# A change to a kernel

A Trainium2 kernel in raw Bass. Each change is traced through the code before it is run; then its result is given, and at the end why.

## The inputs

The reference program's inputs, by name, type and shape:

~~~text
x: float32 [32, 128, 256]
ctx_1024: float32 [32, 128, 256]
g_xattn: float32 [1]
g_ffn: float32 [1]
L0_xattn_wq_w: float32 [256, 256]
L0_xattn_wq_b: float32 [256]
L0_xattn_wk_w: float32 [256, 256]
L0_xattn_wk_b: float32 [256]
L0_xattn_wv_w: float32 [256, 256]
L0_xattn_wv_b: float32 [256]
L0_xattn_dense_w: float32 [256, 256]
L0_xattn_dense_b: float32 [256]
L0_ffn_router_w: float32 [256, 14]
L0_ffn_w1: float32 [14, 256, 512]
L0_ffn_b1: float32 [14, 512]
L0_ffn_w2: float32 [14, 512, 256]
L0_ffn_b2: float32 [14, 256]
~~~

## The kernel

This version passes the check below. Parts that the changes do not touch are left out, as marked.

~~~python
from contextlib import ExitStack
import numpy as np
import concourse.bass as bass
from concourse import mybir
P = 128
B = 32
D = 256
DC = D // P
H = 16
DH = D // H
HQ = 4
QUADS = H // HQ
VP = 3
VW = VP * DH + 1
E = 14
F = 512
FC = F // P
TOK = B * P
# ... lines 19 to 21 left out
IDLE_ROWS = (SLOTS - TOK // P) * P
ROW = 2 * D
NEG = -1.0e9
# ... lines 25 to 31 stand in the diff
I32 = mybir.dt.int32
ALU = mybir.AluOpType
ACT = mybir.ActivationFunctionType
AX_X = mybir.AxisListType.X
CONST_COLS = {}
def build_constants():
# ... lines 38 to 40 left out
    blocks = {
        "ident": (p == j),
# ... lines 43 to 52 left out
    at = 0
# ... lines 54 to 57 left out
class Batch:
# ... lines 59 to 61 left out
        self.slot = k % 4
        self.par = k % 2
        self.round = i + k // 4
        self.static = isinstance(i, int)
    def ok(self, last=B - 1):
        return not self.static or 0 <= self.n <= last
    def back(self, k):
        return Batch(self.i, self.k - k)
def wait(eng, sem, value):
    if isinstance(value, int) and value <= 0:
        return
    eng.wait_ge(sem, value)
def run_steps(eng, step, deepest=7):
    first = -(-deepest // 4)
    for t in range(4 * first):
        step(Batch(0, t))
    with eng.Fori(first, B // 4) as i:
        for j in range(4):
            step(Batch(i, j))
    for t in range(B, B + deepest):
        step(Batch(B // 4, t - B))
def flamingo_kernel(nc, x, ctxt, gates, wq, wk, wv, wd, bqk, bv, bd, rw, w1, w2, b12, consts, out):
    token_rows = nc.dram_tensor("token_rows", [TOK + P, ROW], F32, kind="Internal").ap()
    token_names = nc.dram_tensor("token_names", [NAMES, 2], I32, kind="Internal").ap()
    x_view = x.rearrange("b s d -> s b d")
    out_rows = out.rearrange("b s d -> (b s) d")
    with ExitStack() as ctx:
        def sb(name, shape, dt=F32):
            return ctx.enter_context(nc.sbuf_tensor(name, shape, dt))
        def sem(name):
            return ctx.enter_context(nc.semaphore(name))
# ... lines 93 to 95 left out
        def const(name):
            a, b = CONST_COLS[name]
            return C[:, a:b]
        ident = const("ident")
        ident_bf = sb("ident_bf", [P, P], BF16)
        causal_bf = sb("causal_bf", [P, HQ, P], BF16)
        before_bf = sb("before_bf", [P, P], BF16)
        ones_bf = sb("ones_bf", [P, P], BF16)
        select_bf = sb("select_bf", [P, E, P], BF16)
        bias_parts = sb("bias_parts", [P, F + D], BF16)
        rows = sb("rows", [P, 4, ROW])
        gate_raw = sb("gate_raw", [P, 2])
        gate = sb("gate", [P, 2])
        half = sb("half", [P, 1])
        logits = sb("logits", [P, 4, E])
        onehot = sb("onehot", [P, 2, E], BF16)
        pair_seen = sb("pair_seen", [P, E], BF16)
        seen = sb("seen", [P, E], BF16)
        route_max = sb("route_max", [P, 2])
        route_eq = sb("route_eq", [P, 2, E])
        route_order = sb("route_order", [P, 2, E])
        route_pick = sb("route_pick", [P, 2])
        shifted = sb("shifted", [P, 2, E])
# ... lines 119 to 125 stand in the diff
        name = sb("name", [P, 4, 2], I32)
        stats = sb("stats", [P, 4, 6])
        moments = sb("moments", [P, 4, 2])
        rstd = sb("rstd", [P, 4, 2])
        stats2 = sb("stats2", [P, 4, 6])
        moments2 = sb("moments2", [P, 4, 2])
        rstd2 = sb("rstd2", [P, 4, 2])
        negmax = sb("negmax", [P, 2, H])
        rsum = sb("rsum", [P, H])
        ARENA = 14900
        arena = sb("arena", [P, ARENA])
# ... lines 137 to 141 left out
        wq_sb = part(DC * D).rearrange("p (c n) -> p c n", c=DC)
        wk_sb = part(DC * D).rearrange("p (c n) -> p c n", c=DC)
        wv_sb = part(DC * D).rearrange("p (c n) -> p c n", c=DC)
        wd_sb = part(DC * D).rearrange("p (c n) -> p c n", c=DC)
        rw_sb = part(DC * E).rearrange("p (c n) -> p c n", c=DC)
        bqk_sb = part(2 * DC)
        bv_sb = part(DC)
        resid_bias = part(D)
        x_in = part(4 * D).rearrange("p (r d) -> p r d", r=4)
        c_in = part(4 * D).rearrange("p (r c s) -> p r c s", r=4, c=DC)
        x_biased = part(4 * D).rearrange("p (r d) -> p r d", r=4)
        xn = part(2 * D).rearrange("p (r d) -> p r d", r=2)
        xh_t = part(2 * 2 * D).rearrange("p (r c s) -> p r c s", r=2, c=4)
        q_t = part(2 * D).rearrange("p (r c s) -> p r c s", r=2, c=DC)
        k_t = part(D).rearrange("p (c s) -> p c s", c=DC)
# ... lines 157 to 161 left out
        probs = part(QUADS * HQ * P).rearrange("p (q v k) -> p q v k", q=QUADS, v=HQ)
# ... lines 163 to 165 left out
        attn_t = part(D)
# ... lines 167 to 192 left out
        bank = [ctx.enter_context(nc.psum_tensor(f"bank{k}", [P, 512], F32)) for k in range(8)]
# ... lines 194 to 199 left out
        x_loaded = [sem(f"x_loaded{r}") for r in range(4)]
# ... lines 201 to 210 left out
        stats_done = sem("stats_done")
        moments_ready = sem("moments_ready")
        rstd_step = sem("rstd_step")
        xn_ready = sem("xn_ready")
        x_used = sem("x_used")
# ... lines 216 to 222 stand in the diff
        v_split_step = sem("v_split_step")
        values_ready = sem("values_ready")
        probs_high_ready = sem("probs_high_ready")
        rstd_ready = sem("rstd_ready")
# ... lines 227 to 237 stand in the diff
        rsum_ready = sem("rsum_ready")
        token_written = sem("token_written")
# ... lines 240 to 247 stand in the diff
        moments2_ready = sem("moments2_ready")
        rstd2_step = sem("rstd2_step")
        h_ready = sem("h_ready")
        route_step = sem("route_step")
        shifted_ready = sem("shifted_ready")
        onehot_ready = sem("onehot_ready")
        exp_logits_ready = sem("exp_logits_ready")
        rank_masked = sem("rank_masked")
        pos_summed = sem("pos_summed")
        seen_ready = sem("seen_ready")
        pos_ready = sem("pos_ready")
        row_stored = [sem(f"row_stored{r}") for r in range(4)]
        name_stored = [sem(f"name_stored{r}") for r in range(4)]
# ... lines 261 to 263 left out
        vector_waits = sem("vector_waits")
# ... lines 265 to 281 left out
        def _(sp):
            sp.dma_start(C[:, :], consts).then_inc(consts_loaded, 16)
            def hold(sem_, value):
                wait(sp, sem_, value)
                if not isinstance(value, int):
                    sp.sem_inc(load_waits, 1)
            def load(b):
                hold(x_used, b.n - 3)
                hold(xn_ready, b.n - 3)
                sp.dma_start(x_in[:, b.slot, :], x_view[:, bass.ds(b.n, 1), :]
                             .rearrange("s b d -> s (b d)")).then_inc(x_loaded[b.slot], 16)
                hold(v_done, b.n - 3)
                sp.dma_start(c_in[:, b.slot, :, :].rearrange("p c s -> p (c s)"),
                             ctxt[:, bass.ds(b.n, 1), :].rearrange("p b n -> p (b n)")
                             ).then_inc(c_loaded[b.slot], 16)
            def store(b):
# ... lines 298 to 304 stand in the diff
                    load(t)
# ... lines 306 to 312 stand in the diff
            def load_names(r, s):
                row = sp.value_load(slot_rows[0:1, bass.ds(s, 1)], min_val=0, max_val=NAMES - P)
                sp.dma_start(slot_names[:, bass.ds(s, 1), :].rearrange("p s o -> p (s o)"), token_names[bass.ds(row, P), :]
# ... lines 316 to 318 left out
            with sp.Fori(1, SLOTS // R) as i:
                for k in range(R):
                    hold(names_loaded[k], i * 16)
                    load_names(k, i * R + k)
        @block.gpsimd
        def _(pool):
# ... lines 325 to 334 left out
            pool.dma_start(token_rows[TOK:TOK + P, :], rows[:, 3, :]).then_inc(idle_written, 16)
# ... lines 336 to 349 left out
            link(pool.tensor_tensor(bias_rest, bias_rest, bias_mid, ALU.subtract))
# ... lines 351 to 356 left out
            def hold(sem_, value):
                wait(pool, sem_, value)
                if not isinstance(value, int):
                    pool.sem_inc(pool_waits, 1)
            def inverse_std(b, var, rs, counter, done_):
                pool.tensor_scalar(rs[:, b.slot, 0:1], var, EPS, None, ALU.add).then_inc(counter, 1)
# ... lines 363 to 369 stand in the diff
                    raw, rest = (w.rearrange("p (h w) -> p h w", h=H) for w in (v_raw, v_rest))
# ... lines 371 to 376 stand in the diff
                    pool.tensor_copy(part_of(1), rest).then_inc(v_split_step, 1)
                    hold(v_split_step, a2.n * 3 + 3)
                    pool.tensor_tensor(part_of(2), rest, part_of(1), ALU.subtract).then_inc(values_ready, 1)
                if a.ok():
                    hold(x_loaded[a.slot], (a.round + 1) * 16)
# ... lines 382 to 407 stand in the diff
                            k_masked[:, a1.par, ch, :, :],
                            k_t[:, ch, :].rearrange("p (o s) -> p o s", o=1).to_broadcast([P, HQ, P]),
# ... lines 410 to 416 stand in the diff
            def fetch(r, s, rnd):
                hold(names_loaded[r], rnd * 16 + 16)
                pool.tensor_copy(fetch_idx[:, r:r + 1], slot_names[:, bass.ds(s, 1), 0]).then_inc(fetch_named, 1)
                hold(fetch_named, s + 1)
                pool.indirect_dma_start(
                    out=g_rows[:, r, :], out_offset=None, in_=token_rows,
                    in_offset=bass.IndirectOffsetOnAxis(ap=fetch_idx[:, r:r + 1], axis=0)
                ).then_inc(rows_fetched[r], 16)
            def store(r, s):
                hold(idx_ready, s + 1)
                hold(out_ready, s + 1)
                pool.indirect_dma_start(
# ... lines 429 to 442 left out
        def _(act):
            act.dma_start(gate_raw[:, :], gates.to_broadcast([P, 2])).then_inc(small_loaded, 16)
            act.dma_start(bqk_sb, bqk).then_inc(small_loaded, 16)
            act.dma_start(bv_sb, bv).then_inc(small_loaded, 16)
            act.dma_start(bd_rep, bd.to_broadcast([P, D])).then_inc(small_loaded, 16)
            for e in range(E):
                act.dma_start(W1[:, e, :, :].rearrange("p c n -> p (c n)"), w1[e]).then_inc(experts_loaded, 16)
                act.dma_start(W2[:, e, :, :].rearrange("p c n -> p (c n)"), w2[e]).then_inc(experts_loaded, 16)
# ... lines 451 to 499 stand in the diff
                act.activation(hid[:, k, :], hid_bank[k][:, :], ACT.Gelu).then_inc(hid_ready, 1)
            with act.Fori(0, SLOTS // R) as i:
# ... lines 502 to 504 left out
        def _(dve):
            dve.wait_ge(consts_loaded, 16)
            dve.tensor_copy(ident_bf[:, :], ident)
            dve.tensor_copy(causal_bf[:, :, :], const("causal").rearrange("p (o k) -> p o k", o=1)
                            .to_broadcast([P, HQ, P]))
            dve.tensor_copy(before_bf[:, :], const("before"))
            dve.tensor_copy(select_bf[:, :, :], const("select").rearrange("p (e o) -> p e o", o=1)
                            .to_broadcast([P, E, P])).then_inc(consts_cast, 1)
# ... lines 513 to 516 left out
            dve.tensor_tensor(resid_bias, bank[7][:, 0:D], bd_rep, ALU.add).then_inc(bv_spread, 1)
            dve.wait_ge(bv_spread, 2)
            dve.wait_ge(tanh_done, 1)
            dve.tensor_scalar(resid_bias, resid_bias, gate[:, 0:1], None, ALU.mult).then_inc(resid_bias_ready, 1)
            dve.tensor_scalar(wd_sb, wd_sb, gate[:, 0:1], None, ALU.mult).then_inc(wd_scaled, 1)
            def step(t):
                a, a1, b, c, d, e, f = t, t.back(1), t.back(2), t.back(3), t.back(4), t.back(5), t.back(6)
                routes = e.ok() and e.par == 1
                def maxima(q):
                    dve.wait_ge(scores_ready, b.n * 4 + (q + 1))
                    dve.tensor_reduce(negmax[:, b.par, q * HQ:(q + 1) * HQ],
                                      bank[q][:, :].rearrange("p (v k) -> p v k", v=HQ),
                                      axis=AX_X, op=ALU.max, negate=True).then_inc(max_ready, 1)
# ... lines 530 to 542 stand in the diff
                    dve.wait_ge(rsum_ready, n.n * 2 + (hf + 1))
                    dve.wait_ge(av_half_read, n.n * 2 + (hf + 1))
                    ins = dve.tensor_tensor(attn.rearrange("p (h w) -> p h w", h=H)[:, 8 * hf:8 * hf + 8, :], raw,
                                            rsum[:, 8 * hf:8 * hf + 8].rearrange("p (h o) -> p h o", o=1)
                                            .to_broadcast([P, 8, DH]), ALU.mult)
                    if hf == 1:
                        ins.then_inc(attn_ready, 1)
                def normed(n, dst, src, mom, rs, ready, signal):
# ... lines 551 to 638 stand in the diff
                    dve.tensor_tensor(route_eq[:, :, :], pair, top, ALU.is_equal).then_inc(route_step, 1)
                    dve.tensor_tensor(shifted[:, :, :], pair, top, ALU.subtract).then_inc(shifted_ready, 2)
                    dve.wait_ge(route_step, base + 2)
                    dve.tensor_tensor(route_order[:, :, :], route_eq[:, :, :],
                                      const("first").rearrange("p (o e) -> p o e", o=1).to_broadcast([P, 2, E]),
                                      ALU.mult).then_inc(route_step, 1)
                    dve.wait_ge(route_step, base + 3)
                    dve.tensor_reduce(route_pick[:, :], route_order[:, :, :], axis=AX_X,
                                      op=ALU.max).then_inc(route_step, 1)
                    dve.wait_ge(route_step, base + 4)
# ... lines 649 to 657 stand in the diff
            def link(ins):
                done[0] += 1
                ins.then_inc(table_step, 1)
                dve.wait_ge(table_step, done[0])
            def over_e(ap, n):
                return ap.rearrange("p (s o) -> p s o", o=1).to_broadcast([P, n, E])
            def over_s(ap):
                return ap.rearrange("p (o e) -> p o e", o=1).to_broadcast([P, SLOTS, E])
            dve.wait_ge(counts_done, 1)
            dve.memset(t_one, 1.0)
            link(dve.tensor_copy(t_cnt, bank[7][:, 0:E]))
            link(dve.tensor_tensor(t_cmp, t_cnt.rearrange("p (e o) -> p e o", o=1).to_broadcast([P, E, B]),
# ... lines 670 to 673 left out
            link(dve.tensor_tensor(t_a, over_s(t_cum), over_e(const("slot"), SLOTS), ALU.is_le))
# ... lines 675 to 677 left out
            link(dve.tensor_tensor(t_c, const("slot"), t_c, ALU.subtract))
# ... lines 679 to 684 left out
            def up(r, s):
                dve.wait_ge(gx_transposed, s + 1)
                dve.tensor_copy(g_xt[:, r, :, :].rearrange("p c s -> p (c s)"), bank[3][:, 0:D]).then_inc(gx_ready, 1)
            def down(r, s):
                dve.wait_ge(hid_transposed, s + 1)
                dve.tensor_copy(hid_t[:, r, :, :].rearrange("p c s -> p (c s)"), bank[4][:, :]).then_inc(hid_t_ready, 1)
            def result(r, s, rnd):
                wait(dve, out_stored[r], rnd * 16)
# ... lines 693 to 696 left out
                dve.scalar_tensor_tensor(g_out[:, r, :], bank[5][:, 0:D], g_name[:, r, 1:2].bitcast(F32),
                                         g_rows[:, r, D:2 * D], ALU.mult, ALU.add).then_inc(out_ready, 1)
# ... lines 699 to 713 left out
        def _(pe):
            pe.wait_ge(attn_w_loaded, 16 * 5)
            pe.wait_ge(bv_spread, 1)
            for ch in range(DC):
                ins = pe.matmul(bank[7][:, 0:D], bv_rep[:, ch, :], wd_sb[:, ch, :], start=(ch == 0), stop=(ch == DC - 1))
            ins.then_inc(out_bias_done, 1)
            pe.wait_ge(resid_bias_ready, 1)
# ... lines 721 to 727 stand in the diff
                        wait(pe, probs_ready, b.n * 4 + (q - 3))
                        pe.matmul(bank[q][:, :], ident_bf[:, :], causal_bf[:, :, :].rearrange("p v k -> p (v k)"),
                                  start=True, stop=False)
                    for r in range(2):
                        q = 2 * ch + r
                        g = slice(64 * r, 64 * r + 64)
                        pe.matmul(bank[q][:, :], q_t[g, b.par, ch, :],
                                  k_masked[g, b.par, ch, :, :].rearrange("p v k -> p (v k)"),
                                  start=False, stop=True).then_inc(scores_ready, 1)
# ... lines 737 to 743 stand in the diff
                    for v in range(HQ):
                        h = q * HQ + v
                        at = (h % 8) * VW
                        for o in range(2):
                            ins = pe.matmul(bank[7][:, at:at + VW], probs_t[:, q % 2, o, v, :],
# ... lines 749 to 754 stand in the diff
                    attend(c, 3)
                if b.ok():
# ... lines 757 to 773 stand in the diff
                            ins = pe.transpose(bank[6][:, ch * P:(ch + 1) * P], xn[:, a1.par, ch * P:(ch + 1) * P], ident)
                    if d.ok():
                        pe.wait_ge(h_ready, d.n + 1)
                        for ch in range(DC):
# ... lines 778 to 796 stand in the diff
                                src = xh_t[:, t.par, ch, :] if k == 0 else c_in[:, a1.slot, ch, :]
                                ins = pe.matmul(bank[6][:, at:at + P], w[:, ch, half_ * P:(half_ + 1) * P], src,
# ... lines 799 to 837 stand in the diff
            pe.wait_ge(seen_ready, B)
            pe.matmul(bank[7][:, 0:E], ones_bf[:, :], seen[:, :], start=True, stop=True).then_inc(counts_done, 1)
            pe.wait_ge(tables_ready, 1)
            pe.wait_ge(experts_loaded, 16 * 2 * E)
            def up_in(r, s, rnd):
# ... lines 843 to 845 left out
                for ch in range(DC):
                    ins = pe.transpose(bank[3][:, ch * P:(ch + 1) * P], g_rows[:, r, ch * P:(ch + 1) * P], ident)
# ... lines 848 to 930 left out
~~~

## The check

Each version is built for the chip and then run in the instruction-level simulator with its race detector on. The run must end, and the outputs must be finite and agree with the reference within bounds. A version can fail by a data race, a semaphore race, a deadlock, NaN or inf, wrong values, a read of memory that it has not written, or a refusal by the build. The simulator fills memory that was never written with NaN and refuses most reads of bytes that still belong to an earlier tile.

## Change 1, to the kernel above

~~~diff
--- before.py
+++ after.py
@@ -25,7 +25,8 @@
 EPS = 1e-5
 NO_TOKEN = TOK
 NAMES = E * REGION + IDLE_ROWS
-RANK = D + 16
+LOGIT = D
+RANK = LOGIT + 16
 F32 = mybir.dt.float32
 BF16 = mybir.dt.bfloat16
 F16 = mybir.dt.float16
@@ -119,7 +120,6 @@
         exp_logits = sb("exp_logits", [P, 2, E])
         exp_sum = sb("exp_sum", [P, 2])
         exp_inv = sb("exp_inv", [P, 2])
-        rank = sb("rank", [P, 2, E])
         rank_at = sb("rank_at", [P, 2, E])
         pos_f = sb("pos_f", [P, 2])
         pos = sb("pos", [P, 4], I32)
@@ -216,7 +216,6 @@
         xh_transposed = sem("xh_transposed")
         xh_ready = sem("xh_ready")
         qk_done = sem("qk_done")
-        qk_ready = sem("qk_ready")
         k_masked_ready = sem("k_masked_ready")
         v_done = sem("v_done")
         v_raw_ready = sem("v_raw_ready")
@@ -227,11 +226,11 @@
         rstd2_ready = sem("rstd2_ready")
         av_half_read = sem("av_half_read")
         attn_raw_step = sem("attn_raw_step")
-        logits_ready = sem("logits_ready")
-        rank_ready = sem("rank_ready")
         scores_ready = sem("scores_ready")
         max_ready = sem("max_ready")
         probs_ready = sem("probs_ready")
+        q_ready = sem("q_ready")
+        k_ready = sem("k_ready")
         probs_transposed = sem("probs_transposed")
         probs_t_ready = sem("probs_t_ready")
         av_done = sem("av_done")
@@ -240,8 +239,8 @@
         weight_ready = sem("weight_ready")
         wd_scaled = sem("wd_scaled")
         attn_ready = sem("attn_ready")
-        attn_transposed = sem("attn_transposed")
-        attn_t_ready = sem("attn_t_ready")
+        mixed_done = sem("mixed_done")
+        mixed_ready = sem("mixed_ready")
         dense_done = sem("dense_done")
         x2_ready = sem("x2_ready")
         stats2_done = sem("stats2_done")
@@ -298,7 +297,7 @@
                 hold(h_ready, b.n + 1)
                 sp.dma_start(token_rows[bass.ds(b.n * P, P), :], rows[:, b.slot, :]).then_inc(row_stored[b.slot], 16)
             def step(t):
-                b = t.back(8)
+                b = t.back(6)
                 if b.ok():
                     store(b)
                 if t.ok():
@@ -306,7 +305,7 @@
                 if t.static and t.n == 0:
                     for dst, src in ((wq_sb, wq), (wk_sb, wk), (wv_sb, wv), (wd_sb, wd), (rw_sb, rw)):
                         sp.dma_start(dst, src).then_inc(attn_w_loaded, 16)
-            run_steps(sp, step, deepest=8)
+            run_steps(sp, step)
             for r in range(4):
                 hold(name_stored[r], 16 * (B // 4) + 16)
             hold(tables_ready, 1)
@@ -363,7 +362,7 @@
                 hold(counter, b.n + 1)
                 pool.tensor_tensor(rs[:, b.slot, 1:2], rs[:, b.slot, 0:1], half[:, :], ALU.pow).then_inc(done_, 1)
             def step(t):
-                a, a1, a2, c, f = t, t.back(1), t.back(2), t.back(3), t.back(7)
+                a, a1, a2, d, g = t, t.back(1), t.back(2), t.back(4), t.back(7)
                 if a2.ok():
                     def part_of(k):
                         return values[:, a2.par, :, k * DH:(k + 1) * DH]
@@ -371,6 +370,10 @@
                     hold(v_raw_ready, a2.n + 1)
                     hold(av_done, a2.n * 4 - 4)
                     pool.tensor_copy(part_of(0), raw).then_inc(v_split_step, 1)
+                if d.ok():
+                    hold(moments2_ready, d.n + 1)
+                    inverse_std(d, moments2[:, d.slot, 1:2], rstd2, rstd2_step, rstd2_ready)
+                if a2.ok():
                     hold(v_split_step, a2.n * 3 + 1)
                     pool.tensor_tensor(rest, raw, part_of(0), ALU.subtract).then_inc(v_split_step, 1)
                     hold(v_split_step, a2.n * 3 + 2)
@@ -382,26 +385,23 @@
                     hold(x2_ready, a.n - 3)
                     pool.tensor_tensor(x_biased[:, a.slot, :], x_in[:, a.slot, :], resid_bias,
                                        ALU.add).then_inc(x_used, 1)
+                if g.ok() and g.par == 1:
+                    for b in (g.back(1), g):
+                        hold(name_stored[b.slot], b.round * 16 + 16)
+                        pool.tensor_copy(name[:, b.slot, 0:1],
+                                         const("token")[:, bass.ds(b.n, 1)]).then_inc(token_written, 1)
+                    hold(token_written, g.n + 1)
+                    hold(pos_ready, g.n + 1)
+                    hold(weight_ready, g.n + 1)
+                    for b in (g.back(1), g):
+                        pool.indirect_dma_start(
+                            out=token_names, out_offset=bass.IndirectOffsetOnAxis(ap=pos[:, b.slot:b.slot + 1], axis=0),
+                            in_=name[:, b.slot, :], in_offset=None).then_inc(name_stored[b.slot], 16)
                 if a.ok():
                     hold(moments_ready, a.n + 1)
                     inverse_std(a, moments[:, a.slot, 1:2], rstd, rstd_step, rstd_ready)
-                if f.ok() and f.par == 1:
-                    for b in (f.back(1), f):
-                        hold(name_stored[b.slot], b.round * 16 + 16)
-                        pool.tensor_copy(name[:, b.slot, 0:1],
-                                         const("token")[:, bass.ds(b.n, 1)]).then_inc(token_written, 1)
-                    hold(token_written, f.n + 1)
-                    hold(pos_ready, f.n + 1)
-                    hold(weight_ready, f.n + 1)
-                    for b in (f.back(1), f):
-                        pool.indirect_dma_start(
-                            out=token_names, out_offset=bass.IndirectOffsetOnAxis(ap=pos[:, b.slot:b.slot + 1], axis=0),
-                            in_=name[:, b.slot, :], in_offset=None).then_inc(name_stored[b.slot], 16)
-                if c.ok():
-                    hold(moments2_ready, c.n + 1)
-                    inverse_std(c, moments2[:, c.slot, 1:2], rstd2, rstd2_step, rstd2_ready)
                 if a1.ok():
-                    hold(qk_ready, a1.n + 1)
+                    hold(k_ready, a1.n + 1)
                     hold(scores_ready, a1.n * 4 - 4)
                     for ch in range(DC):
                         ins = pool.tensor_tensor(
@@ -410,7 +410,7 @@
                             const("headmask").rearrange("p (v o) -> p v o", o=1).to_broadcast([P, HQ, P]),
                             ALU.mult)
                     ins.then_inc(k_masked_ready, 1)
-            run_steps(pool, step, deepest=8)
+            run_steps(pool, step)
             for r in range(4):
                 hold(row_stored[r], 16 * (B // 4))
             hold(tables_ready, 1)
@@ -451,49 +451,57 @@
             act.wait_ge(small_loaded, 64)
             act.activation(gate[:, :], gate_raw[:, :], ACT.Tanh).then_inc(tanh_done, 1)
             def step(t):
-                a1, b, c, d, e = t.back(1), t.back(2), t.back(3), t.back(4), t.back(5)
+                a1, b, c, d, e = (t.back(k) for k in range(1, 6))
+                def exponentials(q):
+                    act.wait_ge(max_ready, b.n * 4 + (q + 1))
+                    wait(act, probs_transposed, b.n * 4 + (q - 3))
+                    for v in range(HQ):
+                        h = q * HQ + v
+                        ins = act.activation(probs[:, q, v, :], bank[q][:, v * P:(v + 1) * P], ACT.Exp,
+                                             bias=negmax[:, b.par, h:h + 1])
+                    ins.then_inc(probs_ready, 1)
                 def high_probs(q):
                     act.wait_ge(probs_transposed, b.n * 4 + (q + 1))
                     wait(act, av_done, b.n * 4 + (q - 1))
                     act.activation(probs_t[:, q % 2, 0, :, :].rearrange("p v s -> p (v s)"),
-                                   bank[4 + q % 2][:, :], ACT.Copy).then_inc(probs_high_ready, 1)
-                def transposed_rows():
-                        lo, hi = (0 if a1.ok() else DC), (4 if d.ok() else DC)
-                        act.wait_ge(xh_transposed, t.n)
-                        wait(act, v_done, t.n - 2)
-                        act.activation(xh_t[:, t.par, lo:hi, :].rearrange("p c s -> p (c s)"),
-                                       bank[6][:, lo * P:hi * P], ACT.Copy).then_inc(xh_ready, 1)
-                if b.ok():
-                    for q in range(QUADS):
-                        act.wait_ge(max_ready, b.n * 4 + (q + 1))
-                        wait(act, probs_transposed, b.n * 4 + (q - 3))
-                        for v in range(HQ):
-                            h = q * HQ + v
-                            ins = act.activation(probs[:, q, v, :], bank[q][:, v * P:(v + 1) * P], ACT.Exp,
-                                                 bias=negmax[:, b.par, h:h + 1])
-                        ins.then_inc(probs_ready, 1)
+                                   bank[5 - q % 2][:, :], ACT.Copy).then_inc(probs_high_ready, 1)
+                if b.ok():
                     for q in range(3):
-                        if q == 0:
-                            transposed_rows()
-                        high_probs(q)
-                elif a1.ok() or d.ok():
-                    transposed_rows()
+                        exponentials(q)
+                if a1.ok() or d.ok():
+                    lo, hi = (0 if a1.ok() else DC), (4 if d.ok() else DC)
+                    act.wait_ge(xh_transposed, t.n)
+                    if t.back(6).ok() or not t.static:
+                        act.wait_ge(mixed_done, t.n - 3)
+                    else:
+                        wait(act, qk_done, a1.n - 1)
+                    act.activation(xh_t[:, t.par, lo:hi, :].rearrange("p c s -> p (c s)"),
+                                   bank[6][:, lo * P:hi * P], ACT.Copy).then_inc(xh_ready, 1)
+                if b.ok():
+                    high_probs(0)
+                    exponentials(3)
+                if b.ok():
+                    high_probs(1)
+                if a1.ok():
+                    act.wait_ge(qk_done, a1.n + 1)
+                    wait(act, k_masked_ready, a1.n)
+                    for ch in range(DC):
+                        ins = act.activation(k_t[:, ch, :], bank[6][:, (DC + ch) * P:(DC + ch + 1) * P],
+                                             ACT.Identity, bias=bqk_sb[:, DC + ch:DC + ch + 1])
+                    ins.then_inc(k_ready, 1)
+                if b.ok():
+                    high_probs(2)
                 if e.ok() and e.par == 1:
                     act.wait_ge(shifted_ready, e.n + 1)
                     act.activation(exp_logits[:, :, :], shifted[:, :, :], ACT.Exp).then_inc(exp_logits_ready, 2)
+                if b.ok():
+                    high_probs(3)
                 if a1.ok():
-                    act.wait_ge(v_done, t.n)
+                    act.wait_ge(v_done, a1.n + 1)
+                    if c.ok():
+                        act.wait_ge(dense_done, c.n + 1)
                     wait(act, values_ready, a1.n)
                     act.activation(v_raw, bank[6][:, 0:D], ACT.Copy).then_inc(v_raw_ready, 1)
-                if d.ok():
-                    act.wait_ge(v_done, t.n)
-                    act.activation(logits[:, d.slot, :], bank[6][:, D:D + E], ACT.Copy).then_inc(logits_ready, 1)
-                if e.ok() and e.par == 1:
-                    act.wait_ge(v_done, t.n)
-                    act.activation(rank[:, :, :], bank[6][:, RANK:RANK + 2 * E].rearrange("p (r e) -> p r e", r=2),
-                                   ACT.Copy).then_inc(rank_ready, 2)
-                if b.ok():
-                    high_probs(3)
             run_steps(act, step)
             def gelu(k, s):
                 act.wait_ge(hid_done, s + 1)
@@ -530,13 +538,13 @@
                 def transposed_probs(q):
                     dve.wait_ge(probs_high_ready, b.n * 4 + (q + 1))
                     high, low = (probs_t[:, q % 2, o, :, :].rearrange("p v s -> p (v s)") for o in range(2))
-                    dve.tensor_tensor(low, bank[4 + q % 2][:, :], high, ALU.subtract).then_inc(probs_t_ready, 1)
+                    dve.tensor_tensor(low, bank[5 - q % 2][:, :], high, ALU.subtract).then_inc(probs_t_ready, 1)
                 def half_attention(n, hf):
                     raw = attn_raw.rearrange("p (h w) -> p h w", h=H)[:, 8 * hf:8 * hf + 8, :]
                     av = bank[7][:, 0:8 * VW].rearrange("p (h w) -> p h w", h=8)
                     dve.wait_ge(av_done, n.n * 4 + (2 * hf + 2))
                     if hf == 0:
-                        wait(dve, attn_transposed, n.n)
+                        wait(dve, mixed_done, n.n)
                     dve.reciprocal(rsum[:, 8 * hf:8 * hf + 8], av[:, :, VP * DH]).then_inc(rsum_ready, 1)
                     dve.tensor_reduce(raw, av[:, :, 0:VP * DH].rearrange("p h (k w) -> p h w k", k=VP),
                                       axis=AX_X, op=ALU.add).then_inc(av_half_read, 1)
@@ -551,88 +559,50 @@
                     dve.wait_ge(ready, n.n + 1)
                     dve.tensor_scalar(dst, src, mom[:, n.slot, 0:1], rs[:, n.slot, 1:2],
                                       ALU.subtract, ALU.mult).then_inc(signal, 1)
-                if b.ok():
-                    maxima(0)
-                    maxima(1)
+                if d.ok():
+                    dve.wait_ge(dense_done, d.n + 1)
+                    dve.wait_ge(v_raw_ready, min(t.n - 1, B) if t.static else t.n - 1)
+                    dve.wait_ge(x_used, d.n + 1)
+                    wait(dve, row_stored[d.slot], d.round * 16)
+                    dve.tensor_tensor(rows[:, d.slot, D:2 * D], bank[6][:, D:2 * D], x_biased[:, d.slot, :],
+                                      ALU.add).then_inc(x2_ready, 1)
+                    dve.wait_ge(x2_ready, d.n + 1)
+                    dve.bn_stats(stats2[:, d.slot, :], rows[:, d.slot, D:2 * D]).then_inc(stats2_done, 1)
+                    dve.wait_ge(stats2_done, d.n + 1)
+                    dve.sem_inc(vector_waits, 1)
+                    dve.bn_aggr(moments2[:, d.slot, :], stats2[:, d.slot, :]).then_inc(moments2_ready, 1)
                 if a1.ok():
                     wait(dve, xh_transposed, a1.n - 1)
                     normed(a1, xn[:, a1.par, :], x_in[:, a1.slot, :], moments, rstd, rstd_ready, xn_ready)
+                if b.ok():
+                    maxima(0)
+                    maxima(1)
+                if c.ok():
+                    half_attention(c, 1)
                 if d.ok():
                     normed(d, rows[:, d.slot, 0:D], rows[:, d.slot, D:2 * D], moments2, rstd2, rstd2_ready, h_ready)
-                if c.ok():
-                    half_attention(c, 1)
                 if b.ok():
                     maxima(2)
                     maxima(3)
-                if c.ok():
-                    dve.wait_ge(attn_transposed, c.n + 1)
-                    wait(dve, dense_done, c.n)
-                    dve.tensor_copy(attn_t, bank[4][:, 0:D]).then_inc(attn_t_ready, 1)
-                if f.ok() and f.par == 1:
-                    base = (f.n - 1) * 4
-                    dve.wait_ge(exp_logits_ready, f.n + 1)
-                    dve.tensor_reduce(exp_sum[:, :], exp_logits[:, :, :], axis=AX_X,
-                                      op=ALU.add).then_inc(route_step, 1)
-                    dve.wait_ge(onehot_ready, f.n + 1)
-                    dve.tensor_tensor(pair_seen[:, :], onehot[:, 0, :], onehot[:, 1, :],
-                                      ALU.add).then_inc(route_step, 1)
-                    dve.wait_ge(route_step, base + 5)
-                    dve.reciprocal(exp_inv[:, :], exp_sum[:, :]).then_inc(route_step, 1)
-                    dve.wait_ge(route_step, base + 6)
-                    dve.wait_ge(rank_ready, f.n + 1)
-                    dve.tensor_tensor(seen[:, :], seen[:, :], pair_seen[:, :], ALU.add).then_inc(seen_ready, 2)
-                    dve.wait_ge(route_step, base + 7)
-                    for n in (f.back(1), f):
-                        wait(dve, name_stored[n.slot], n.round * 16 + 16)
-                    dve.tensor_scalar(name[:, f.slot - 1:f.slot + 1, 1].bitcast(F32),
-                                      exp_inv[:, :], gate[:, 1:2], None, ALU.mult).then_inc(weight_ready, 2)
-                    dve.tensor_tensor(rank_at[:, :, :], rank[:, :, :],
-                                      const("region").rearrange("p (o e) -> p o e", o=1).to_broadcast([P, 2, E]),
-                                      ALU.add).then_inc(route_step, 1)
-                    dve.wait_ge(route_step, base + 8)
-                    dve.tensor_tensor(rank_at[:, :, :], rank_at[:, :, :], onehot[:, :, :],
-                                      ALU.mult).then_inc(rank_masked, 2)
-                    dve.wait_ge(rank_masked, f.n + 1)
-                    dve.tensor_reduce(pos_f[:, :], rank_at[:, :, :], axis=AX_X,
-                                      op=ALU.add).then_inc(pos_summed, 2)
-                    dve.wait_ge(pos_summed, f.n + 1)
-                    dve.tensor_copy(pos[:, f.slot - 1:f.slot + 1], pos_f[:, :]).then_inc(pos_ready, 2)
-                if a.ok():
-                    dve.wait_ge(x_loaded[a.slot], (a.round + 1) * 16)
-                    dve.bn_stats(stats[:, a.slot, :], x_in[:, a.slot, :]).then_inc(stats_done, 1)
-                    dve.wait_ge(stats_done, a.n + 1)
-                    dve.sem_inc(vector_waits, 1)
-                    dve.bn_aggr(moments[:, a.slot, :], stats[:, a.slot, :]).then_inc(moments_ready, 1)
-                if c.ok():
-                    dve.wait_ge(dense_done, c.n + 1)
-                    dve.wait_ge(x_used, c.n + 1)
-                    wait(dve, row_stored[c.slot], c.round * 16)
-                    dve.tensor_tensor(rows[:, c.slot, D:2 * D], bank[5][:, 0:D], x_biased[:, c.slot, :],
-                                      ALU.add).then_inc(x2_ready, 1)
-                    dve.wait_ge(x2_ready, c.n + 1)
-                    dve.bn_stats(stats2[:, c.slot, :], rows[:, c.slot, D:2 * D]).then_inc(stats2_done, 1)
-                    dve.wait_ge(stats2_done, c.n + 1)
-                    dve.sem_inc(vector_waits, 1)
-                    dve.bn_aggr(moments2[:, c.slot, :], stats2[:, c.slot, :]).then_inc(moments2_ready, 1)
-                if b.ok():
-                    transposed_probs(0)
-                if a1.ok():
-                    dve.wait_ge(qk_done, a1.n + 1)
-                    wait(dve, scores_ready, a1.n * 4 - 4)
-                    wait(dve, k_masked_ready, a1.n)
-                    for ch in range(DC):
-                        dve.tensor_scalar(q_t[:, a1.par, ch, :], bank[6][:, ch * P:(ch + 1) * P],
-                                          bqk_sb[:, ch:ch + 1], float(DH) ** -0.5, ALU.add, ALU.mult)
-                    for ch in range(DC):
-                        ins = dve.tensor_scalar(k_t[:, ch, :], bank[6][:, (DC + ch) * P:(DC + ch + 1) * P],
-                                                bqk_sb[:, DC + ch:DC + ch + 1], None, ALU.add)
-                    ins.then_inc(qk_ready, 1)
-                if b.ok():
-                    transposed_probs(1)
+                if c.ok() or e.ok() or (f.ok() and f.par == 1):
+                    dve.wait_ge(mixed_done, t.n - 2)
+                    if e.ok():
+                        ins = dve.tensor_copy(logits[:, e.slot, :], bank[4][:, LOGIT:LOGIT + E])
+                    if f.ok() and f.par == 1:
+                        dve.wait_ge(onehot_ready, f.n + 1)
+                        ins = dve.tensor_tensor(rank_at[:, :, :],
+                                                bank[4][:, RANK:RANK + 2 * E].rearrange("p (r e) -> p r e", r=2),
+                                                const("region").rearrange("p (o e) -> p o e", o=1)
+                                                .to_broadcast([P, 2, E]), ALU.add)
+                    if c.ok():
+                        wait(dve, dense_done, c.n)
+                        ins = dve.tensor_copy(attn_t, bank[4][:, 0:D])
+                    ins.then_inc(mixed_ready, 1)
                 if routes:
                     pair = logits[:, e.slot - 1:e.slot + 1, :]
                     base = (e.n - 1) * 4
-                    dve.wait_ge(logits_ready, e.n + 1)
+                    dve.wait_ge(mixed_ready, t.n - 2)
+                    wait(dve, mixed_done, t.n - 2)
                     dve.tensor_reduce(route_max[:, :], pair, axis=AX_X, op=ALU.max).then_inc(route_step, 1)
                     dve.wait_ge(route_step, base + 1)
                     top = route_max[:, :].rearrange("p (r o) -> p r o", o=1).to_broadcast([P, 2, E])
@@ -649,9 +619,51 @@
                     dve.tensor_tensor(onehot[:, :, :], route_order[:, :, :],
                                       route_pick[:, :].rearrange("p (r o) -> p r o", o=1).to_broadcast([P, 2, E]),
                                       ALU.is_equal).then_inc(onehot_ready, 2)
-                if b.ok():
+                if a.ok():
+                    dve.wait_ge(x_loaded[a.slot], (a.round + 1) * 16)
+                    dve.bn_stats(stats[:, a.slot, :], x_in[:, a.slot, :]).then_inc(stats_done, 1)
+                    dve.wait_ge(stats_done, a.n + 1)
+                    dve.sem_inc(vector_waits, 1)
+                    dve.bn_aggr(moments[:, a.slot, :], stats[:, a.slot, :]).then_inc(moments_ready, 1)
+                if b.ok():
+                    transposed_probs(0)
+                if a1.ok():
+                    dve.wait_ge(k_ready, a1.n + 1)
+                    wait(dve, scores_ready, a1.n * 4 - 4)
+                    for ch in range(DC):
+                        ins = dve.tensor_scalar(q_t[:, a1.par, ch, :], bank[6][:, ch * P:(ch + 1) * P],
+                                                bqk_sb[:, ch:ch + 1], float(DH) ** -0.5, ALU.add, ALU.mult)
+                    ins.then_inc(q_ready, 1)
+                if b.ok():
+                    transposed_probs(1)
+                if f.ok() and f.par == 1:
+                    base = (f.n - 1) * 4
+                    dve.wait_ge(exp_logits_ready, f.n + 1)
+                    dve.tensor_reduce(exp_sum[:, :], exp_logits[:, :, :], axis=AX_X,
+                                      op=ALU.add).then_inc(route_step, 1)
+                    dve.wait_ge(onehot_ready, f.n + 1)
+                    dve.tensor_tensor(pair_seen[:, :], onehot[:, 0, :], onehot[:, 1, :],
+                                      ALU.add).then_inc(route_step, 1)
+                    dve.wait_ge(route_step, base + 5)
+                    dve.reciprocal(exp_inv[:, :], exp_sum[:, :]).then_inc(route_step, 1)
+                    dve.wait_ge(route_step, base + 6)
+                    dve.tensor_tensor(seen[:, :], seen[:, :], pair_seen[:, :], ALU.add).then_inc(seen_ready, 2)
+                    dve.wait_ge(route_step, base + 7)
+                    for n in (f.back(1), f):
+                        wait(dve, name_stored[n.slot], n.round * 16 + 16)
+                    dve.tensor_scalar(name[:, f.slot - 1:f.slot + 1, 1].bitcast(F32),
+                                      exp_inv[:, :], gate[:, 1:2], None, ALU.mult).then_inc(weight_ready, 2)
+                    dve.wait_ge(mixed_ready, t.n - 2)
+                    dve.tensor_tensor(rank_at[:, :, :], rank_at[:, :, :], onehot[:, :, :],
+                                      ALU.mult).then_inc(rank_masked, 2)
+                    dve.wait_ge(rank_masked, f.n + 1)
+                    dve.tensor_reduce(pos_f[:, :], rank_at[:, :, :], axis=AX_X,
+                                      op=ALU.add).then_inc(pos_summed, 2)
+                    dve.wait_ge(pos_summed, f.n + 1)
+                    dve.tensor_copy(pos[:, f.slot - 1:f.slot + 1], pos_f[:, :]).then_inc(pos_ready, 2)
+                if b.ok():
+                    transposed_probs(2)
                     half_attention(b, 0)
-                    transposed_probs(2)
                     transposed_probs(3)
             run_steps(dve, step)
             done = [0]
@@ -721,7 +733,7 @@
             pe.wait_ge(consts_cast, 1)
             pe.wait_ge(wd_scaled, 1)
             def step(t):
-                a1, b, c, d, e = t.back(1), t.back(2), t.back(3), t.back(4), t.back(5)
+                a1, b, c, d, e, f = (t.back(k) for k in range(1, 7))
                 def scores(ch):
                     for r in range(2):
                         q = 2 * ch + r
@@ -737,7 +749,7 @@
                 def transpose_probs(q):
                     pe.wait_ge(probs_ready, b.n * 4 + (q + 1))
                     for v in range(HQ):
-                        ins = pe.transpose(bank[4 + q % 2][:, v * P:(v + 1) * P], probs[:, q, v, :], ident)
+                        ins = pe.transpose(bank[5 - q % 2][:, v * P:(v + 1) * P], probs[:, q, v, :], ident)
                     ins.then_inc(probs_transposed, 1)
                 def attend(n, q):
                     pe.wait_ge(probs_t_ready, n.n * 4 + (q + 1))
@@ -749,6 +761,7 @@
                                             values[:, n.par, h, :], start=(o == 0), stop=(o == 1))
                     ins.then_inc(av_done, 1)
                 if b.ok():
+                    pe.wait_ge(q_ready, b.n + 1)
                     pe.wait_ge(k_masked_ready, b.n + 1)
                     scores(0)
                 if c.ok():
@@ -757,17 +770,31 @@
                     scores(1)
                 if c.ok():
                     pe.wait_ge(attn_ready, c.n + 1)
-                    pe.wait_ge(probs_t_ready, c.n * 4 + 4)
                     for ch in range(DC):
                         ins = pe.transpose(bank[4][:, ch * P:(ch + 1) * P], attn[:, ch * P:(ch + 1) * P], ident)
-                    ins.then_inc(attn_transposed, 1)
+                if e.ok():
+                    pe.wait_ge(xh_ready, t.n - 1)
+                    if not c.ok():
+                        pe.wait_ge(mixed_ready, t.n - 3)
+                    for ch in range(DC):
+                        ins = pe.matmul(bank[4][:, LOGIT:LOGIT + E], xh_t[:, 1 - t.par, DC + ch, :], rw_sb[:, ch, :],
+                                        start=(ch == 0), stop=(ch == DC - 1))
+                if f.ok() and f.par == 1:
+                    pe.wait_ge(onehot_ready, f.n + 1)
+                    wait(pe, seen_ready, f.n - 1)
+                    at = bank[4][:, RANK:RANK + 2 * E]
+                    pe.matmul(at, before_bf[:, :], onehot[:, :, :].rearrange("p r e -> p (r e)"),
+                              start=True, stop=False)
+                    pe.matmul(at[:, E:2 * E], ones_bf[:, :], onehot[:, 0, :], start=False, stop=False)
+                    for r in range(2):
+                        ins = pe.matmul(at[:, r * E:(r + 1) * E], ones_bf[:, :], seen[:, :],
+                                        start=False, stop=(r == 1))
+                if c.ok() or e.ok() or (f.ok() and f.par == 1):
+                    ins.then_inc(mixed_done, 1)
                 if a1.ok() or d.ok():
-                    if t.back(2).ok():
-                        pe.wait_ge(v_raw_ready, t.n - 1)
-                    if t.back(5).ok():
-                        pe.wait_ge(logits_ready, t.n - 4)
-                    if t.back(6).ok() and t.back(6).par == 1:
-                        pe.wait_ge(rank_ready, t.n - 5)
+                    wait(pe, v_raw_ready, min(t.n - 1, B) if t.static else t.n - 1)
+                    if d.ok():
+                        pe.wait_ge(x2_ready, d.n + 1)
                     if a1.ok():
                         pe.wait_ge(xn_ready, a1.n + 1)
                         for ch in range(DC):
@@ -778,19 +805,16 @@
                             ins = pe.transpose(bank[6][:, (DC + ch) * P:(DC + ch + 1) * P],
                                                rows[:, d.slot, ch * P:(ch + 1) * P], ident)
                     ins.then_inc(xh_transposed, 1)
-                if c.ok():
-                    pe.wait_ge(attn_t_ready, c.n + 1)
                 if b.ok():
                     transpose_probs(0)
                 if c.ok():
-                    for ch in range(DC):
-                        ins = pe.matmul(bank[5][:, 0:D], attn_t[:, ch * P:(ch + 1) * P], wd_sb[:, ch, :],
-                                        start=(ch == 0), stop=(ch == DC - 1))
-                    ins.then_inc(dense_done, 1)
+                    pe.wait_ge(mixed_ready, t.n - 2)
+                if b.ok():
+                    transpose_probs(1)
                 if a1.ok():
                     pe.wait_ge(xh_ready, t.n)
                     pe.wait_ge(c_loaded[a1.slot], (a1.round + 1) * 16)
-                    for k, w in enumerate((wq_sb, wk_sb)):
+                    for k, w in ((1, wk_sb), (0, wq_sb)):
                         for half_ in range(DC):
                             at = (k * DC + half_) * P
                             for ch in range(DC):
@@ -799,39 +823,25 @@
                                                 start=(ch == 0), stop=(ch == DC - 1))
                     ins.then_inc(qk_done, 1)
                 if b.ok():
-                    if c.ok():
-                        pe.wait_ge(x2_ready, c.n + 1)
-                    transpose_probs(1)
                     pe.wait_ge(values_ready, b.n + 1)
                     attend(b, 0)
                     transpose_probs(2)
                     attend(b, 1)
-                if 1 <= t.k or not t.static or t.i > 0:
-                    ins = None
-                    if a1.ok():
-                        pe.wait_ge(qk_ready, a1.n + 1)
-                        for ch in range(DC):
-                            ins = pe.matmul(bank[6][:, 0:D], c_in[:, a1.slot, ch, :], wv_sb[:, ch, :],
-                                            start=(ch == 0), stop=(ch == DC - 1))
-                    if d.ok():
-                        pe.wait_ge(xh_ready, t.n)
-                        for ch in range(DC):
-                            ins = pe.matmul(bank[6][:, D:D + E], xh_t[:, t.par, DC + ch, :], rw_sb[:, ch, :],
-                                            start=(ch == 0), stop=(ch == DC - 1))
-                    if e.ok() and e.par == 1:
-                        pe.wait_ge(onehot_ready, e.n + 1)
-                        wait(pe, seen_ready, e.n - 1)
-                        at = bank[6][:, RANK:RANK + 2 * E]
-                        pe.matmul(at, before_bf[:, :], onehot[:, :, :].rearrange("p r e -> p (r e)"),
-                                  start=True, stop=False)
-                        pe.matmul(at[:, E:2 * E], ones_bf[:, :], onehot[:, 0, :], start=False, stop=False)
-                        for r in range(2):
-                            ins = pe.matmul(at[:, r * E:(r + 1) * E], ones_bf[:, :], seen[:, :],
-                                            start=False, stop=(r == 1))
-                    if ins is not None:
-                        ins.then_inc(v_done, 1)
-                if b.ok():
                     transpose_probs(3)
+                if a1.ok():
+                    pe.wait_ge(q_ready, a1.n + 1)
+                    for ch in range(DC):
+                        ins = pe.matmul(bank[6][:, 0:D], c_in[:, a1.slot, ch, :], wv_sb[:, ch, :],
+                                        start=(ch == 0), stop=(ch == DC - 1))
+                    ins.then_inc(v_done, 1)
+                elif d.ok():
+                    pe.wait_ge(xh_ready, t.n)
+                if c.ok():
+                    for ch in range(DC):
+                        ins = pe.matmul(bank[6][:, D:2 * D], attn_t[:, ch * P:(ch + 1) * P], wd_sb[:, ch, :],
+                                        start=(ch == 0), stop=(ch == DC - 1))
+                    ins.then_inc(dense_done, 1)
+                if b.ok():
                     pe.wait_ge(av_half_read, b.n * 2 + 1)
                     attend(b, 2)
             run_steps(pe, step)
~~~

### Trace

1. Hunks in order.
 - LOGIT = 256, RANK = 272. The buffer `rank` and the semaphores `qk_ready`, `logits_ready`, `rank_ready`, `attn_transposed`, `attn_t_ready` go. `q_ready`, `k_ready`, `mixed_done`, `mixed_ready` come.
 - SP stores rows at `t.back(6)`, and its depth falls from 8 to 7.
 - Pool: x2 statistics move to d, names move to g, and k masking waits on `k_ready`.
 - ACT: exponentials are interleaved. ACT now makes `k_t` and loses the logits and rank copies.
 - Probability transposes swap banks 4 and 5.
 - DVE: the residual moves to d from bank 6, logits and ranks are read from bank 4, and the f block is reordered.
 - PE: attention transpose, logits and rank share bank 4; dense goes to bank 6 columns 256:512.

2. Step range. With `deepest=7`, `first` is 2: t = 0..7 is static, the loop covers 8..31, and the tail covers 32..38. The last name store is g = 31 at t = 38, and the last row store is n = 31 at t = 37. Both fit.

3. Does `mixed_done` count evenly? PE increments when c (t = 3..34), e (5..36) or odd f (7..37) holds. That is every t from 3 to 37 once, so step t brings it to t-2. DVE waits `mixed_done, t.n - 2` and increments `mixed_ready` under the same condition. The counts match, at t = 3 (1), t = 20 (18) and t = 37 (35).

4. Is bank 4 free when the attention transpose writes it? The removed wait is `probs_t_ready, c.n * 4 + 4`. `attend(c, 3)` is issued earlier on PE and waits `probs_t_ready, n.n * 4 + (q + 1)`, which is the same value for q = 3. That read used bank 5 - 1 = 4, so the line covers it. Afterwards `pe.wait_ge(mixed_ready, t.n - 2)` precedes `transpose_probs(1)`, the next writer of bank 4. At t = 35 and 36 c has ended, and `mixed_ready, t.n - 3` stands in. At t = 37 `onehot_ready` 32 comes from DVE work at t = 36 that followed its own `mixed_ready` wait.

5. Bits in bank 4. The PSUM page of the Trainium skill says a `first_mm` clears the bits of the whole bank but no data. The logits group is closed before rank starts, and rank's first matmul covers all 28 columns (272:300) that the later ones add to. No open group is cut.

6. Bank 6. PE makes k then q. ACT reads k after `qk_done`, DVE reads q after `k_ready`, and V follows `q_ready`. ACT's `v_raw` read waits `dense_done, c.n + 1`, so PE is not writing the dense half then. DVE reads dense after `v_raw_ready, t.n - 1`, so the two readers do not meet. PE's next transposes wait for both `v_raw_ready` and `x2_ready, d.n + 1`. In the tail `elif d.ok()` waits `xh_ready` before dense. These are ordered.

7. `xh_t`. Logits at step t read slot `1 - t.par`, written at t-1; `pe.wait_ge(xh_ready, t.n - 1)` covers that. ACT rewrites slot t.par at step t, whose last reader is logits at t-1; `mixed_done, t.n - 3` is exactly that step. Before t = 6, `qk_done, a1.n - 1` covers the q readers at t-2.

8. Operands. `rank_at` takes one PSUM input and one SBUF constant, so the one-PSUM-input rule for VectorE holds. `k_t` through ACT Identity with a [P, 1] bias is legal. `rank_at` is written before the multiply, which waits `mixed_ready, t.n - 2`.

9. `rank_ready` guarded `seen` against the rank matmul still reading it. The new f block writes `seen` with no wait of its own, but the mixed block of the same step already waited `mixed_done, t.n - 2`, and rank is inside that increment. The `onehot` rewrite is likewise behind `mixed_done` in the routing block.

10. `route_step` lost an increment: the old rank addition ended `.then_inc(route_step, 1)` and was followed by `dve.wait_ge(route_step, base + 8)`. Does the base still agree? In both blocks base is `(n - 1) * 4` over odd n: 0 for n = 1, 8 for n = 3, 16 for n = 5. Eight increments per pair are required.

11. Counting the new code for pair 0/1. Routing at t = 6 (e = 1): `route_max` 1, `route_eq` 2, `route_order` 3, `route_pick` 4; `onehot` increments `onehot_ready` instead, and `shifted` increments `shifted_ready`. The f block at t = 7 (f = 1): `exp_sum` 5, `pair_seen` 6, `exp_inv` 7. Then `seen` raises `seen_ready`, the weight raises `weight_ready`, the multiply raises `rank_masked`, the sum raises `pos_summed`, and the copy raises `pos_ready`. The new addition into `rank_at` has no increment of its own, and the mixed block's last instruction raises only `mixed_ready`. The total is 7.

12. The next pair: t = 8, e.n = 3, base = 8. `route_max` is issued after its waits on `mixed_ready` 6 and `mixed_done` 6, and raises `route_step` to 8. Then `dve.wait_ge(route_step, base + 1)` asks for 9. f at t = 8 is 2, even, so no f block runs there, and the next f work is at t = 9 on the same queue, behind this wait. Could another instruction supply the ninth? The DVE step is printed whole across the hunks and the body, and only the routing and f blocks name `route_step`; no printed line of another engine does. The left-out setup lines cannot be read, but the old code's exact eight per pair with base 0 leaves no room for an extra one.

13. Effect: DVE stops for ever at t = 8. `transposed_probs(0)` of that step never runs, so PE stops at `attend(b, 0)` on `probs_t_ready`, and ACT and Pool starve. An earlier stop is not seen: at t = 7 the waits base+5, +6 and +7 are met by 5, 6 and 7.

14. Remaining places, briefly. `half_attention(b, 0)` waits `mixed_done, n.n`, which is step t's value t-2 and covers the transposes reading `attn`. Pool's statistics for d follow `moments2_ready` raised at the start of the same DVE step, and its early waits concern work already under way. No other fault is found.

15. Weighing: the bank and buffer moves are ordered, and no race is met in t = 0..8. The `route_step` count falls one short per pair, on every schedule, at the second routing pair. The forecast is a hang, with DVE waiting for 9 at a count of 8.

Verdict before the run: it deadlocks (chance of passing: 3 in 100).

### Result

The version deadlocked.

~~~text
DeadlockException: Deadlock detected!
simulate(): machine quiescent with 23 timeline(s) still parked — deadlock:
  core 0 I-1647: parked on SemWait { wait: SyncWait { sync_type: semaphore, id: 145, ant_name: Some("probs_transposed"), wait_mode: sem_ge_reg, wait_value: None, wait_reg: Some("Activation_tmp_1611") }, receive_overhead_ns: 4 }
  core 0 I-189: parked on SemWait { wait: SyncWait { sync_type: semaphore, id: 160, ant_name: Some("h_ready"), wait_mode: sem_ge_reg, wait_value: None, wait_reg: Some("SP_tmp_139") }, receive_overhead_ns: 0 }
  core 0 I-2424: parked on SemWait { wait: SyncWait { sync_type: semaphore, id: 161, ant_name: Some("route_step"), wait_mode: sem_ge_reg, wait_value: None, wait_reg: Some("DVE_tmp_2421") }, receive_overhead_ns: 7 }
  core 0 I-3946: parked on SemWait { wait: SyncWait { sync_type: semaphore, id: 146, ant_name: Some("probs_t_ready"), wait_mode: sem_ge_reg, wait_value: None, wait_reg: Some("PE_tmp_3917") }, receive_overhead_ns: 29 }
[cut]
~~~

## Trying a fix

Steps 10 to 12 found it: DVE's I-2424 is parked on `route_step`, whose base grows by 8 per pair against 7 increments. The repair can restore the eighth; the `exp_inv` reciprocal can supply it, since the `rank_at` addition may already carry `mixed_ready`.

~~~diff
--- before.py
+++ after.py
@@ -646,8 +646,8 @@
                                       ALU.add).then_inc(route_step, 1)
                     dve.wait_ge(route_step, base + 5)
-                    dve.reciprocal(exp_inv[:, :], exp_sum[:, :]).then_inc(route_step, 1)
+                    dve.reciprocal(exp_inv[:, :], exp_sum[:, :]).then_inc(route_step, 2)
                     dve.wait_ge(route_step, base + 6)
                     dve.tensor_tensor(seen[:, :], seen[:, :], pair_seen[:, :], ALU.add).then_inc(seen_ready, 2)
-                    dve.wait_ge(route_step, base + 7)
+                    dve.wait_ge(route_step, base + 8)
                     for n in (f.back(1), f):
                         wait(dve, name_stored[n.slot], n.round * 16 + 16)
~~~

Each pair now counts 4 in routing, then 5, 6 and 8, so the next `base + 1` is reached. The wait for `base + 8` still orders the weight after `exp_inv`, and `mixed_ready` orders the multiply after the `rank_at` addition. The risk is a fault in steps from t = 8 on, which the hang hid; the bank 4, bank 6, `seen` and tail counts recounted from the printed lines show none. Chance of passing: 82 in 100.

The patched version passed the check.

The run confirms that eight counts per pair let all steps finish, and that no second fault lay behind the stop; a chip was not tried. The patch cures the fault. The wait for `base + 8` stands where `base + 7` stood and is met by the same reciprocal, so no order is added and no overlap given up. What goes is the one count per instruction on `route_step`; other semaphores here, such as `onehot_ready`, already took two. Both lines were tested together.

## Why change 1 failed

The rule comes from the code: the increments that one pair gives to `route_step` must equal the stride of `base`, because the count is never reset. Before the change the `rank_at` addition kept the balance: it ended in `.then_inc(route_step, 1)`, with the wait for `base + 8` behind it. A chip would hang too (not run): the Trainium skill's page on debugging hangs lists unsatisfiable semaphore waits as a cause.

The trace in hindsight. The forecast was right. Steps 10 to 12 decided it. Recounted, the `mixed_done` sums of step 3 (1, 18 and 35 at t = 3, 20 and 37) and the step ranges of step 2 also hold. Step 13 named PE's stop on `probs_t_ready`, which the message shows. Step 12 could not read the left-out setup lines and ruled out another increment from the old code's count; the message gives neither step nor count, so that point rests on the code. The orderings closed in steps 4 to 9 stay unchanged in the patched version, whose run reached the later steps that the failing run never did.

To carry over. When a change moves or drops an instruction that raised a cumulative semaphore, recount the increments per round against the stride of the wait's base, and test the first wait of the second round.
